# A change to a kernel

A Trainium2 kernel in raw Bass. Each change is traced through the code before it is run; then its result is given, and at the end why.

## The inputs

From the reference program:

~~~python
kernel_name = 'mk_seq_postln_d1_jaxref_r8_ede411'
_drawn_inputs = setup_inputs
def setup_inputs(seed: int=0):
    np.random.seed(seed)
    _w = jnp.asarray
    def _L0_attn_setup():
        import jax, jax.numpy as jnp
        import numpy as np
        IN_FEATURES = 256
        HEAD_NUM = 64
        D = IN_FEATURES // HEAD_NUM
        SCALE = float(np.sqrt(D))
        key = jax.random.key(seed)
        ks = jax.random.split(key, 9)
        F = IN_FEATURES
        x = jax.random.normal(ks[0], (4, 128, F), dtype=jnp.float32)
        w = lambda k: jax.random.normal(k, (F, F), dtype=jnp.float32) * 0.02
        b = lambda k: jax.random.normal(k, (F,), dtype=jnp.float32) * 0.01
        return {'x': x, 'Wq': w(ks[1]), 'bq': b(ks[2]), 'Wk': w(ks[3]), 'bk': b(ks[4]), 'Wv': w(ks[5]), 'bv': b(ks[6]), 'Wo': w(ks[7]), 'bo': b(ks[8])}
    _L0_attn_in = _L0_attn_setup()
    def _L0_ffn_setup():
        import jax, jax.numpy as jnp
        import numpy as np
        GROUP_SIZE = 64
        def ternary_quant(w_fp32, g=GROUP_SIZE):
            w = w_fp32.astype(jnp.bfloat16)
            w_g = w.reshape(-1, g)
            scale = jnp.clip(jnp.mean(jnp.abs(w_g), axis=-1, keepdims=True), 1e-08, None)
            q = jnp.clip(jnp.round(w_g / scale), -1, 1)
            w_hat = (q * scale).reshape(w.shape)
            return w + jax.lax.stop_gradient(w_hat - w)
        def rms_norm(x):
            eps = jnp.finfo(x.dtype).eps.astype(jnp.float32)
            xf = x.astype(jnp.float32)
            inv = jax.lax.rsqrt(jnp.mean(xf * xf, axis=-1, keepdims=True) + eps)
            return (xf * inv).astype(x.dtype)
        key = jax.random.key(seed)
        k1, k2, k3 = jax.random.split(key, 3)
        B, S, D = (2, 256, 256)
        H = 4 * D
        x = jax.random.normal(k1, (B, S, D), dtype=jnp.float32).astype(jnp.bfloat16)
        w_gate_up = jax.random.normal(k2, (2 * H, D), dtype=jnp.float32) * 0.02
        w_proj = jax.random.normal(k3, (D, H), dtype=jnp.float32) * 0.02
        return {'x': x, 'w_gate_up': w_gate_up, 'w_proj': w_proj}
    _L0_ffn_in = _L0_ffn_setup()
    _d = {'L0_attn_x': _L0_attn_in['x'], 'L0_attn_Wq': _L0_attn_in['Wq'], 'L0_attn_bq': _L0_attn_in['bq'], 'L0_attn_Wk': _L0_attn_in['Wk'], 'L0_attn_bk': _L0_attn_in['bk'], 'L0_attn_Wv': _L0_attn_in['Wv'], 'L0_attn_bv': _L0_attn_in['bv'], 'L0_attn_Wo': _L0_attn_in['Wo'], 'L0_attn_bo': _L0_attn_in['bo'], 'L0_ffn_w_gate_up': _L0_ffn_in['w_gate_up'], 'L0_ffn_w_proj': _L0_ffn_in['w_proj']}
    _x0 = _d['L0_attn_x']
    _d['L0_attn_x'] = jax.random.normal(jax.random.fold_in(jax.random.key(seed), 1), (4, 256, 256), dtype=_x0.dtype)
    del _x0
    return _d
def setup_inputs(seed=0):
    import zlib
    import numpy as np
    out = dict(_drawn_inputs(seed))
    spreads = {}
    factors = {'L0_attn_Wq': 8.0,
     'L0_attn_bq': 8.0,
     'L0_attn_Wk': 8.0,
     'L0_attn_bk': 64.0,
     'L0_attn_Wv': 7.458,
     'L0_attn_bv': 8.0,
     'L0_attn_Wo': 6.632,
     'L0_attn_bo': 26.852}
    for name, (base, spread) in spreads.items():
        noise = np.random.default_rng([zlib.crc32(name.encode()), seed]).standard_normal(out[name].shape)
        drawn = base * np.exp(spread * noise) if base else spread * noise
        out[name] = jnp.asarray(drawn.astype(out[name].dtype))
    for name, factor in factors.items():
        out[name] = (out[name] * factor).astype(out[name].dtype)
    return out
~~~

## The kernel

This version passes the check below. Parts that the changes do not touch are left out, as marked.

~~~python
from contextlib import ExitStack
import numpy as np
import concourse.bass as bass
from concourse import mybir
ALU = mybir.AluOpType
ACT = mybir.ActivationFunctionType
AX_X = mybir.AxisListType.X
F32 = mybir.dt.float32
F32R = mybir.dt.float32r
BF16 = mybir.dt.bfloat16
U16 = mybir.dt.uint16
P = 128
BANK = 512
LN_EPS = 1e-5
RMS_EPS = float(np.finfo(np.float32).eps)
SCALE_FLOOR = 1e-8
GROUP = 64
SIGN_BIT, MAGNITUDE_BITS, BF16_TWO = 0x8000, 0x7FFF, 0x4000
def post_norm_layer(nc: bass.Bass, x, xT, wq, bq, wk, bk, wv, bv, wo, bo, w_gu, w_proj, out):
    B, S, F = x.shape
    ROWS = B * S
    TILES = ROWS // P
    FK = F // P
    ST = S // P
    HEADS = 4
    HD = F // HEADS
    STEPS = B * HEADS
    GU_CHUNKS = w_gu.shape[1]
    PR_CHUNKS = w_proj.shape[1] * F // BANK
    CHUNKS = GU_CHUNKS + PR_CHUNKS
    H = GU_CHUNKS * BANK // FK // 2
    HK = H // P
    HJ = H // BANK
    SCORE_SCALE = 1.0 / float(np.sqrt(HEADS))
    with ExitStack() as ctx:
        def sb(name, shape, dt):
            return ctx.enter_context(nc.sbuf_tensor(name, shape, dt))
        def sem(name):
            return ctx.enter_context(nc.semaphore(name))
# ... lines 40 to 49 left out
        probs = sb("probs", [P, 3, ST, S], F32)
        probs_T = sb("probs_T", [P, 4, ST, S], F32)
# ... lines 52 to 59 left out
        w_raw = sb("w_raw", [P, GU_CHUNKS, BANK], F32)
        w_bf = sb("w_bf", [P, CHUNKS, BANK], BF16)
        w_abs = sb("w_abs", [P, CHUNKS, BANK], BF16)
        w_half = sb("w_half", [P, CHUNKS, BANK], BF16)
        s_half = sb("s_half", [P, 2, BANK], BF16)
        w_tern = sb("w_tern", [P, CHUNKS, BANK], BF16)
        w_fin = sb("w_fin", [P, CHUNKS, BANK], F32R)
        ident = sb("ident", [P, P], F32)
# ... lines 68 to 86 left out
        bank = [ctx.enter_context(nc.psum_tensor(f"bank{i}", [P, BANK], F32)) for i in range(8)]
        proj_bank = bank[0:2]
        score_bank = bank[2:4]
        trans_bank = bank[4:6]
# ... lines 91 to 93 left out
        in_xT = [sem("in_xT0"), sem("in_xT1")]
        in_wq, in_wk, in_wv, in_wo = sem("in_wq"), sem("in_wk"), sem("in_wv"), sem("in_wo")
        in_bias = sem("in_bias")
        in_bv, in_bo, in_x = sem("in_bv"), sem("in_bo"), sem("in_x")
        in_w = [sem(f"in_w{i}") for i in range(3)]
        consts = sem("consts")
        mean_ready = sem("mean_ready")
        bq_ready = sem("bq_ready")
        xbo_ready = sem("xbo_ready")
        proj_ready = sem("proj_ready")
        qk_ready = sem("qk_ready")
        v_ready = sem("v_ready")
# ... lines 106 to 110 left out
        pt_ready = sem("pt_ready")
        pt_even = sem("pt_even")
        pt_odd = sem("pt_odd")
        pv_done = sem("pv_done")
        feats_ready = sem("feats_ready")
# ... lines 116 to 122 left out
        x1T_lo_ready = sem("x1T_lo_ready")
        wb_ready = sem("wb_ready")
        bits_ready = sem("bits_ready")
        scale_ready = sem("scale_ready")
        mask_ready = sem("mask_ready")
        tern_ready = sem("tern_ready")
        ste_seq = sem("ste_seq")
        w_final = sem("w_final")
# ... lines 131 to 137 left out
        hT_lo_ready = sem("hT_lo_ready")
        y_ready = sem("y_ready")
# ... lines 140 to 146 left out
        groups = [(kind, half, i) for half in range(2)
                  for kind, i in (("q", 0), ("k", 0), ("v", 0), ("q", 1), ("k", 1), ("v", 1))]
        uses = groups[:6]
        fill = {}
        for n in range(1, STEPS):
            new = []
            if n <= 6:
                new.append(groups[5 + n])
            if n <= CHUNKS:
                new.append(("scale", n - 1, 0))
            fill[n] = list(range(len(uses), len(uses) + len(new)))
            uses += new
        freed, counts = [], {"qk": 0, "v": 0, "scale": 0}
        for kind, _, _ in uses:
            which = "qk" if kind in "qk" else kind
            counts[which] += 1
            freed.append(({"qk": qk_ready, "v": v_ready, "scale": scale_ready}[which], counts[which]))
        def use_of(kind, a, i):
            return uses.index((kind, a, i))
        def qk_value(kind, half, ct):
            return freed[use_of(kind, half, ct)][1]
        block = ctx.enter_context(nc.Block())
# ... lines 169 to 191 left out
        def _(act):
# ... lines 193 to 196 left out
            def take_qk(p):
# ... lines 198 to 203 left out
                else:
                    act.activation(k_T[:, ct, cols], proj_bank[p % 2][:, :], ACT.Identity,
                                   bias=bk_s[:, ct:ct + 1]).then_inc(qk_ready, 1)
            def exponentials(n):
                act.wait_ge(max_ready, n + 1)
                if n >= 3:
                    act.wait_ge(pt_ready, n - 2)
                for st in range(ST):
                    act.activation(probs[:, n % 3, st, :], score_bank[n % 2][:, st * S:(st + 1) * S],
                                   ACT.Exp, bias=neg_max[:, n, st:st + 1],
                                   accum_out=row_sum[:, n, st:st + 1]).then_inc(exp_done, 1)
            def take_pt(n):
                act.wait_ge(pt_ready, n + 1)
                if n >= 4:
                    act.wait_ge(pv_done, n // 2 - 1)
                act.copy(probs_T[:, n % 4, :, :].rearrange("p k s -> p (k s)"),
                         trans_bank[n % 2][:, :]).then_inc(pt_even, 1)
            def take_feats(b):
                act.wait_ge(pv_done, 2 * b + 2)
                if b >= 2:
                    act.wait_ge(attn_ready, b - 1)
                act.copy(feats_T[:, b % 2, :, :].rearrange("p k s -> p (k s)"),
                         feat_bank[:, :]).then_inc(feats_ready, 1)
            def split_x1T(b):
                act.wait_ge(x1T_ready, b + 1)
                act.copy(x1T_hi[:, :, b * S:(b + 1) * S],
                         attn_bank[:, :].rearrange("p (k s) -> p k s", k=FK)).then_inc(x1T_hi_ready, 1)
            def weights_bf16(c):
                act.wait_ge(in_w[c // 4], 16)
                act.copy(w_bf[:, c, :], w_raw[:, c % GU_CHUNKS, :]).then_inc(wb_ready, 1)
            act.wait_ge(in_bias, 32)
            act.wait_ge(bq_ready, 1)
            for p in range(6):
                if uses[p][0] in "qk":
                    take_qk(p)
                if p == 1:
                    weights_bf16(0)
            for n in range(STEPS + 4):
                if n >= 2 and n % 2 == 0 and n - 2 < STEPS:
                    take_pt(n - 2)
                if n < STEPS:
                    exponentials(n)
                if n + 1 < CHUNKS:
                    weights_bf16(n + 1)
                for p in fill.get(n, ()):
                    if uses[p][0] in "qk":
                        take_qk(p)
                if n >= 5 and (n - 5) % 4 == 0:
                    take_feats((n - 5) // 4)
                if n >= 8 and n % 4 == 0:
                    split_x1T((n - 8) // 4)
            def silu(i, j):
                act.wait_ge(gate_ready, 2 * i + j + 1)
                if i >= 2:
                    act.wait_ge(hT_ready, 2 * (i - 2) + j + 1)
                    act.wait_ge(sq_ready, i - 1)
                act.activation(h[:, i % 2, j, :], proj_bank[j][:, :], ACT.Silu).then_inc(silu_done, 1)
            def squares(i):
                act.wait_ge(h_ready, 2 * i + 2)
                if i >= 1:
                    act.wait_ge(sq_ready, i)
                act.activation(h_square[:, :], h[:, i % 2, :, :].rearrange("p j n -> p (j n)"),
                               ACT.Square, accum_out=sq_sum[:, i:i + 1]).then_inc(sq_ready, 1)
            def split_hT(i, j):
                act.wait_ge(hT_ready, 2 * i + j + 1)
                if i >= 2:
                    act.wait_ge(y_ready, i - 1)
                act.copy(hT_hi[:, i % 2, j, :], trans_bank[j][:, :]).then_inc(hT_hi_ready, 1)
            for i in range(TILES + 1):
                for j in range(HJ):
                    if i < TILES:
                        silu(i, j)
                    if i >= 1:
                        split_hT(i - 1, j)
                    if i == 0 and j == 0:
                        split_x1T(B - 1)
                if i < TILES:
                    squares(i)
        @block.vector
        def _(dve):
            dve.memset(group_mean[:, :], 0.0).then_inc(mean_ready, 1)
            dve.wait_ge(mean_ready, 1)
            for g in range(P // GROUP):
                part = slice(g * GROUP, (g + 1) * GROUP)
# ... lines 288 to 290 left out
            def take_v(p):
                _, half, i = uses[p]
                t = half * (TILES // 2) + 2 * i
                dve.wait_ge(proj_ready, p + 1)
                dve.wait_ge(in_bv, 32)
                dve.tensor_tensor(v_rows[:, t:t + 2, :].rearrange("p t n -> p (t n)"), proj_bank[p % 2][:, :],
                                  bv_s[:, :, :].rearrange("p t n -> p (t n)"), ALU.add).then_inc(v_ready, 1)
            def row_max(n):
                dve.wait_ge(scores_ready, n + 1)
                dve.tensor_reduce(neg_max[:, n, :], score_bank[n % 2][:, :].rearrange("p (t s) -> p t s", t=ST),
                                  AX_X, ALU.max, negate=True).then_inc(max_ready, 1)
            def normalise(n):
# ... lines 303 to 305 left out
                for st in range(ST):
                    pr = probs[:, n % 3, st, :]
                    dve.tensor_scalar(pr, pr, inv_sum[:, n, st:st + 1], None, ALU.mult).then_inc(norm_done, 1)
            def take_pt(n):
                dve.wait_ge(pt_ready, n + 1)
                if n >= 4:
                    dve.wait_ge(pv_done, n // 2 - 1)
                dve.tensor_copy(probs_T[:, n % 4, :, :].rearrange("p k s -> p (k s)"),
                                trans_bank[n % 2][:, :]).then_inc(pt_odd, 1)
            def weight_bits(c):
                dve.wait_ge(wb_ready, c + 1)
                wb = w_bf[:, c, :]
                dve.tensor_scalar(w_abs[:, c, :].bitcast(U16), wb.bitcast(U16), MAGNITUDE_BITS, None,
                                  ALU.bitwise_and).then_inc(bits_ready, 1)
                dve.wait_ge(bits_ready, 3 * c + 1)
                dve.tensor_scalar(w_half[:, c, :], w_abs[:, c, :], 0.5, None, ALU.mult).then_inc(bits_ready, 1)
                dve.tensor_scalar(wb.bitcast(U16), wb.bitcast(U16), SIGN_BIT, BF16_TWO,
                                  ALU.bitwise_and, ALU.bitwise_or).then_inc(bits_ready, 1)
            def ternary(c):
                p = use_of("scale", c, 0)
                dve.wait_ge(proj_ready, p + 1)
                if c >= 2:
                    dve.wait_ge(tern_ready, c - 1)
                dve.tensor_scalar(s_half[:, c % 2, :], proj_bank[p % 2][:, :], SCALE_FLOOR_BF16, 0.5,
                                  ALU.max, ALU.mult).then_inc(scale_ready, 1)
                dve.wait_ge(scale_ready, c + 1)
                dve.tensor_tensor(w_tern[:, c, :], w_abs[:, c, :], s_half[:, c % 2, :],
                                  ALU.is_gt).then_inc(mask_ready, 1)
                dve.wait_ge(mask_ready, c + 1)
                dve.tensor_tensor(w_tern[:, c, :], w_tern[:, c, :], s_half[:, c % 2, :],
                                  ALU.mult).then_inc(tern_ready, 1)
            def norm1(b):
                ts = range(b * ST, (b + 1) * ST)
                dve.wait_ge(attn_ready, b + 1)
# ... lines 340 to 354 left out
            def norm1_apply(b):
                dve.wait_ge(ln1_pow, b + 1)
                for st in range(ST):
                    t = b * ST + st
                    dve.tensor_scalar(x1_rows[:, t, :], x1_pre[:, st, :], ln1_mv[:, t, 0:1],
                                      ln1_rstd[:, t:t + 1], ALU.subtract, ALU.mult).then_inc(x1_ready, 1)
            def split_x1T(b):
                dve.wait_ge(x1T_hi_ready, b + 1)
                dve.tensor_tensor(x1T_lo[:, :, b * S:(b + 1) * S],
                                  attn_bank[:, :].rearrange("p (k s) -> p k s", k=FK),
                                  x1T_hi[:, :, b * S:(b + 1) * S].bitcast(F32),
                                  ALU.subtract).then_inc(x1T_lo_ready, 1)
            for p in range(6):
                if uses[p][0] == "v":
                    take_v(p)
                if p == 3:
                    weight_bits(0)
            for n in range(STEPS + 4):
                if n < STEPS:
                    row_max(n)
                if n >= 2 and n % 2 == 1 and n - 2 < STEPS:
                    take_pt(n - 2)
                if 1 <= n <= CHUNKS:
                    ternary(n - 1)
                if n + 1 < CHUNKS:
                    weight_bits(n + 1)
                for p in fill.get(n, ()):
                    if uses[p][0] == "v":
                        take_v(p)
                if n >= 6 and (n - 6) % 4 == 0:
                    norm1((n - 6) // 4)
                if n < STEPS:
                    normalise(n)
                if n >= 7 and (n - 7) % 4 == 0:
                    norm1_apply((n - 7) // 4)
                if n >= 8 and n % 4 == 0:
                    split_x1T((n - 8) // 4)
            def gated(i, j):
                dve.wait_ge(silu_done, 2 * i + j + 1)
                dve.wait_ge(up_ready, 2 * i + j + 1)
                dve.tensor_tensor(h[:, i % 2, j, :], score_bank[j][:, :], h[:, i % 2, j, :],
                                  ALU.mult).then_inc(h_ready, 1)
            def split_hT(i, j):
                dve.wait_ge(hT_hi_ready, 2 * i + j + 1)
                if i >= 2:
                    dve.wait_ge(y_ready, i - 1)
                dve.tensor_tensor(hT_lo[:, i % 2, j, :], trans_bank[j][:, :],
                                  hT_hi[:, i % 2, j, :].bitcast(F32), ALU.subtract).then_inc(hT_lo_ready, 1)
            def mean_square(i):
                dve.wait_ge(sq_ready, i + 1)
                dve.tensor_scalar(rms_ve[:, i:i + 1], sq_sum[:, i:i + 1], 1.0 / H, RMS_EPS,
                                  ALU.mult, ALU.add).then_inc(rms_seq, 1)
# ... lines 407 to 421 left out
            def norm2_apply(i):
                dve.wait_ge(ln2_pow, i + 1)
                dve.tensor_scalar(out_rows[:, i, :], z[:, i % 2, :], ln2_mv[:, i, 0:1], ln2_rstd[:, i:i + 1],
                                  ALU.subtract, ALU.mult).then_inc(out_ready, 1)
            for i in range(TILES + 2):
                for j in range(HJ):
                    if i < TILES:
                        gated(i, j)
                    if i == 0 and j == 0:
                        split_x1T(B - 1)
                    if 1 <= i <= TILES:
                        split_hT(i - 1, j)
                    if j == 0 and i >= 2:
                        norm2(i - 2)
                    if j == 1 and i >= 2:
                        norm2_apply(i - 2)
                if i < TILES:
                    mean_square(i)
        @block.gpsimd
        def _(pool):
            pool.memset(ident[:, :], 0.0).then_inc(consts, 1)
            pool.memset(half_pow[:, :], -0.5).then_inc(consts, 1)
            pool.wait_ge(consts, 2)
            pool.affine_select(out=ident[:, :], in_=ident[:, :], compare_op=ALU.not_equal, fill=1.0,
                               base=0, pattern=[[-1, P]], channel_multiplier=1).then_inc(consts, 1)
            def add_bo(b):
                xs = x_rows[:, b * ST:(b + 1) * ST, :]
                pool.tensor_tensor(xs, xs, bo_s[:, :, :], ALU.add).then_inc(xbo_ready, 1)
            def straight_through(c):
                t = w_tern[:, c, :]
                pool.wait_ge(tern_ready, c + 1)
                pool.wait_ge(bits_ready, 3 * c + 3)
                pool.tensor_tensor(t, t, w_half[:, c, :], ALU.subtract).then_inc(ste_seq, 1)
                pool.wait_ge(ste_seq, 2 * c + 1)
                pool.tensor_tensor(t, t, w_half[:, c, :], ALU.add).then_inc(ste_seq, 1)
                pool.wait_ge(ste_seq, 2 * c + 2)
                pool.tensor_tensor(w_fin[:, c, :], t, w_bf[:, c, :], ALU.mult).then_inc(w_final, 1)
            def ln1_power(b):
                pool.wait_ge(ln1_seq, 5 * b + 5)
                pool.tensor_tensor(ln1_rstd[:, b * ST:(b + 1) * ST], ln1_ve[:, b * ST:(b + 1) * ST],
                                   half_pow[:, 0:ST], ALU.pow).then_inc(ln1_pow, 1)
            pool.wait_ge(in_x, 16)
            pool.wait_ge(in_bo, 32)
            for c in range(CHUNKS):
                if c < B:
                    add_bo(c)
                if c % 4 == 2 and c >= 6:
                    ln1_power((c - 6) // 4)
                straight_through(c)
# ... lines 471 to 484 left out
        def _(pe):
            def fill_bank(p):
                kind, a, i = uses[p]
                if p >= 2:
                    pe.wait_ge(*freed[p - 2])
                ps = proj_bank[p % 2]
                if kind == "scale":
                    pe.wait_ge(bits_ready, 3 * a + 1)
# ... lines 493 to 517 left out
            def transposes(n):
                pe.wait_ge(norm_done, 2 * n + 2)
                if n >= 2:
                    pe.wait_ge(pt_odd if n % 2 else pt_even, n // 2)
                for k in range(ST):
                    for st in range(ST):
                        last = pe.transpose(trans_bank[n % 2][:, k * S + st * P:k * S + (st + 1) * P],
                                            probs[:, n % 3, st, k * P:(k + 1) * P], ident[:, :])
                last.then_inc(pt_ready, 1)
            def weighted_values(m):
                b, ct = m // 2, m % 2
                pe.wait_ge(pt_even, m + 1)
                pe.wait_ge(pt_odd, m + 1)
                pe.wait_ge(v_ready, b + 1)
                if ct == 0 and b >= 1:
                    pe.wait_ge(feats_ready, b)
                for k in range(ST):
                    for u in range(2):
# ... lines 536 to 559 left out
            def gate_up(i, j):
                b = i // ST
                pe.wait_ge(x1T_lo_ready, b + 1)
                for gu, ps, ready in ((0, proj_bank[j], gate_ready), (1, score_bank[j], up_ready)):
                    if i == 0:
                        pe.wait_ge(w_final, 4 * j + 2 * gu + 2)
                        if gu == 0:
                            pe.wait_ge(scale_ready, CHUNKS)
                        else:
                            pe.wait_ge(exp_done, 2 * STEPS)
                    elif gu == 0:
                        pe.wait_ge(silu_done, 2 * (i - 1) + j + 1)
# ... lines 572 to 580 left out
            def transpose_h(i, j):
                pe.wait_ge(h_ready, 2 * i + j + 1)
                if i >= 1:
                    pe.wait_ge(hT_lo_ready, 2 * (i - 1) + j + 1)
                else:
                    pe.wait_ge(pt_odd if j else pt_even, STEPS // 2)
                for u in range(BANK // P):
                    last = pe.transpose(trans_bank[j][:, u * P:(u + 1) * P], h[:, i % 2, j, u * P:(u + 1) * P],
                                        ident[:, :])
                last.then_inc(hT_ready, 1)
            def down(i):
                if i >= 2:
                    pe.wait_ge(z_ready, i - 1)
                for k in range(HK):
                    j, u = divmod(k, BANK // P)
                    if u == 0:
                        pe.wait_ge(hT_lo_ready, 2 * i + j + 1)
                    if i == 0 and k % 2 == 0:
                        pe.wait_ge(w_final, GU_CHUNKS + k // 2 + 1)
# ... lines 600 to 603 left out
                last.then_inc(y_ready, 1)
            pe.wait_ge(in_xT[0], 16)
            pe.wait_ge(in_wq, 16)
            for p in range(6):
                if p == 1:
                    pe.wait_ge(in_wk, 16)
                if p == 2:
                    pe.wait_ge(in_wv, 16)
                fill_bank(p)
            pe.wait_ge(consts, 3)
            pe.wait_ge(mean_ready, 1 + P // GROUP)
            for n in range(STEPS + 4):
                if n < STEPS:
                    scores(n)
                if n >= 3 and n % 2 == 1 and (n - 3) // 2 < STEPS // 2:
                    weighted_values((n - 3) // 2)
                if n == 1:
                    pe.wait_ge(in_xT[1], 16)
                for p in fill.get(n, ()):
                    fill_bank(p)
                if n >= 6 and (n - 6) % 4 == 0:
                    attention_out((n - 6) // 4)
                if 1 <= n <= STEPS:
                    transposes(n - 1)
                if n >= 8 and n % 4 == 0:
                    transpose_x1((n - 8) // 4)
            for i in range(TILES + 1):
                for j in range(HJ):
                    if i < TILES:
                        gate_up(i, j)
                    if i == 0 and j == 0:
                        transpose_x1(B - 1)
                    if i >= 1:
                        transpose_h(i - 1, j)
                if i >= 1:
                    down(i - 1)
def _bf16(value):
    bits = int(np.float32(value).view(np.uint32))
    bits = (bits + 0x7FFF + ((bits >> 16) & 1)) & 0xFFFF0000
    return float(np.uint32(bits).view(np.float32))
SCALE_FLOOR_BF16 = _bf16(SCALE_FLOOR)
def kernel(L0_attn_x, L0_attn_Wq, L0_attn_bq, L0_attn_Wk, L0_attn_bk, L0_attn_Wv, L0_attn_bv, L0_attn_Wo,
# ... lines 646 to 651 left out
    B, S, F = x.shape
    xT = _np.ascontiguousarray(x.reshape(B * S, F // 128, 128).transpose(2, 1, 0))
    gu = _np.asarray(L0_ffn_w_gate_up)
    H = gu.shape[0] // 2
    gu = gu.reshape(2, H // 512, 512, F // 128, 128).transpose(4, 1, 0, 3, 2)
    gu = _np.ascontiguousarray(gu.reshape(128, -1, 512))
    pr = _np.ascontiguousarray(_np.asarray(L0_ffn_w_proj).reshape(F, H // 128, 128).transpose(2, 1, 0))
# ... lines 659 to 663 left out
    args = [nc.dram_tensor(n, a.shape, _mybir.dt.from_np(a.dtype), kind="ExternalInput").ap()
            for n, a in arrays.items()]
    out = nc.dram_tensor("out_0_dram", (B, S, F), _mybir.dt.float32, kind="ExternalOutput").ap()
# ... lines 667 to 670 left out
~~~

## The check

Each version is built for the chip and then run in the instruction-level simulator with its race detector on. The run must end, and the outputs must be finite and agree with the reference within bounds. A version can fail by a data race, a semaphore race, a deadlock, NaN or inf, wrong values, a read of memory that it has not written, or a refusal by the build. The simulator fills memory that was never written with NaN and refuses most reads of bytes that still belong to an earlier tile.

## Change 1, to the kernel above

~~~diff
--- before.py
+++ after.py
@@ -47,7 +47,7 @@
         q_T = sb("q_T", [P, FK, ROWS], F32)
         k_T = sb("k_T", [P, FK, ROWS], F32)
         v_rows = sb("v_rows", [P, TILES, F], F32)
-        probs = sb("probs", [P, 3, ST, S], F32)
+        probs = sb("probs", [P, 4, ST, S], F32)
         probs_T = sb("probs_T", [P, 4, ST, S], F32)
         feats_T = sb("feats_T", [P, 2, FK, S], F32)
         x1_pre = sb("x1_pre", [P, ST, F], F32)
@@ -61,8 +61,8 @@
         w_bf = sb("w_bf", [P, CHUNKS, BANK], BF16)
         w_abs = sb("w_abs", [P, CHUNKS, BANK], BF16)
         w_half = sb("w_half", [P, CHUNKS, BANK], BF16)
-        s_half = sb("s_half", [P, 2, BANK], BF16)
-        w_tern = sb("w_tern", [P, CHUNKS, BANK], BF16)
+        s_half = sb("s_half", [P, 2, 2, BANK], BF16)
+        w_tern = sb("w_tern", [P, 4, 2, BANK], BF16)
         w_fin = sb("w_fin", [P, CHUNKS, BANK], F32R)
         ident = sb("ident", [P, P], F32)
         group_mean = sb("group_mean", [P, P], BF16)
@@ -109,8 +109,7 @@
         inv_ready = sem("inv_ready")
         norm_done = sem("norm_done")
         pt_ready = sem("pt_ready")
-        pt_even = sem("pt_even")
-        pt_odd = sem("pt_odd")
+        pt_taken = sem("pt_taken")
         pv_done = sem("pv_done")
         feats_ready = sem("feats_ready")
         attn_ready = sem("attn_ready")
@@ -123,6 +122,7 @@
         x1T_lo_ready = sem("x1T_lo_ready")
         wb_ready = sem("wb_ready")
         bits_ready = sem("bits_ready")
+        scale_read = sem("scale_read")
         scale_ready = sem("scale_ready")
         mask_ready = sem("mask_ready")
         tern_ready = sem("tern_ready")
@@ -144,23 +144,22 @@
         ln2_pow = sem("ln2_pow")
         out_ready = sem("out_ready")
         stored = sem("stored")
-        groups = [(kind, half, i) for half in range(2)
-                  for kind, i in (("q", 0), ("k", 0), ("v", 0), ("q", 1), ("k", 1), ("v", 1))]
-        uses = groups[:6]
-        fill = {}
-        for n in range(1, STEPS):
-            new = []
-            if n <= 6:
-                new.append(groups[5 + n])
-            if n <= CHUNKS:
-                new.append(("scale", n - 1, 0))
-            fill[n] = list(range(len(uses), len(uses) + len(new)))
-            uses += new
+        PAIRS = CHUNKS // 2
+        plan = {-1: [("q", 0, 0), ("k", 0, 0)], 0: [("q", 0, 1)], 1: [("k", 0, 1)], 2: [("v", 0, 0)],
+                4: [("v", 0, 1)], 5: [("q", 1, 0)], 6: [("k", 1, 0)], 8: [("q", 1, 1)], 9: [("k", 1, 1)],
+                10: [("v", 1, 0)], 12: [("v", 1, 1)]}
+        MEAN_STEP = [3, 5, 7, 9, 11, 13]
+        for q, n in enumerate(MEAN_STEP):
+            plan[n] = plan.get(n, []) + [("scale", 2 * q, 0), ("scale", 2 * q + 1, 0)]
+        uses, fill = [], {}
+        for n in sorted(plan):
+            fill[n] = range(len(uses), len(uses) + len(plan[n]))
+            uses += plan[n]
         freed, counts = [], {"qk": 0, "v": 0, "scale": 0}
         for kind, _, _ in uses:
             which = "qk" if kind in "qk" else kind
             counts[which] += 1
-            freed.append(({"qk": qk_ready, "v": v_ready, "scale": scale_ready}[which], counts[which]))
+            freed.append(({"qk": qk_ready, "v": v_ready, "scale": scale_read}[which], counts[which]))
         def use_of(kind, a, i):
             return uses.index((kind, a, i))
         def qk_value(kind, half, ct):
@@ -206,10 +205,10 @@
                                    bias=bk_s[:, ct:ct + 1]).then_inc(qk_ready, 1)
             def exponentials(n):
                 act.wait_ge(max_ready, n + 1)
-                if n >= 3:
-                    act.wait_ge(pt_ready, n - 2)
+                if n >= 4:
+                    act.wait_ge(pt_ready, n - 3)
                 for st in range(ST):
-                    act.activation(probs[:, n % 3, st, :], score_bank[n % 2][:, st * S:(st + 1) * S],
+                    act.activation(probs[:, n % 4, st, :], score_bank[n % 2][:, st * S:(st + 1) * S],
                                    ACT.Exp, bias=neg_max[:, n, st:st + 1],
                                    accum_out=row_sum[:, n, st:st + 1]).then_inc(exp_done, 1)
             def take_pt(n):
@@ -217,7 +216,7 @@
                 if n >= 4:
                     act.wait_ge(pv_done, n // 2 - 1)
                 act.copy(probs_T[:, n % 4, :, :].rearrange("p k s -> p (k s)"),
-                         trans_bank[n % 2][:, :]).then_inc(pt_even, 1)
+                         trans_bank[n % 2][:, :]).then_inc(pt_taken, 1)
             def take_feats(b):
                 act.wait_ge(pv_done, 2 * b + 2)
                 if b >= 2:
@@ -228,30 +227,16 @@
                 act.wait_ge(x1T_ready, b + 1)
                 act.copy(x1T_hi[:, :, b * S:(b + 1) * S],
                          attn_bank[:, :].rearrange("p (k s) -> p k s", k=FK)).then_inc(x1T_hi_ready, 1)
-            def weights_bf16(c):
-                act.wait_ge(in_w[c // 4], 16)
-                act.copy(w_bf[:, c, :], w_raw[:, c % GU_CHUNKS, :]).then_inc(wb_ready, 1)
-            act.wait_ge(in_bias, 32)
-            act.wait_ge(bq_ready, 1)
-            for p in range(6):
-                if uses[p][0] in "qk":
-                    take_qk(p)
-                if p == 1:
-                    weights_bf16(0)
-            for n in range(STEPS + 4):
-                if n >= 2 and n % 2 == 0 and n - 2 < STEPS:
-                    take_pt(n - 2)
-                if n < STEPS:
-                    exponentials(n)
-                if n + 1 < CHUNKS:
-                    weights_bf16(n + 1)
-                for p in fill.get(n, ()):
-                    if uses[p][0] in "qk":
-                        take_qk(p)
-                if n >= 5 and (n - 5) % 4 == 0:
-                    take_feats((n - 5) // 4)
-                if n >= 8 and n % 4 == 0:
-                    split_x1T((n - 8) // 4)
+            def weights_bf16(q):
+                act.wait_ge(in_w[q // 2], 16)
+                c = 2 * q % GU_CHUNKS
+                act.copy(w_bf[:, 2 * q:2 * q + 2, :], w_raw[:, c:c + 2, :]).then_inc(wb_ready, 1)
+            def take_scale(p):
+                c = uses[p][1]
+                act.wait_ge(proj_ready, p + 1)
+                if c >= 4:
+                    act.wait_ge(tern_ready, c // 2 - 1)
+                act.mul(s_half[:, c // 2 % 2, c % 2, :], proj_bank[p % 2][:, :], 0.5).then_inc(scale_read, 1)
             def silu(i, j):
                 act.wait_ge(gate_ready, 2 * i + j + 1)
                 if i >= 2:
@@ -269,16 +254,44 @@
                 if i >= 2:
                     act.wait_ge(y_ready, i - 1)
                 act.copy(hT_hi[:, i % 2, j, :], trans_bank[j][:, :]).then_inc(hT_hi_ready, 1)
-            for i in range(TILES + 1):
-                for j in range(HJ):
-                    if i < TILES:
-                        silu(i, j)
-                    if i >= 1:
-                        split_hT(i - 1, j)
-                    if i == 0 and j == 0:
-                        split_x1T(B - 1)
-                if i < TILES:
-                    squares(i)
+            act.wait_ge(in_bias, 32)
+            act.wait_ge(bq_ready, 1)
+            for p in fill[-1]:
+                take_qk(p)
+            weights_bf16(0)
+            for n in range(STEPS + 2 * TILES + 1):
+                g = n - STEPS
+                if 0 <= n - 3 < STEPS - 2:
+                    take_pt(n - 3)
+                if g == 1:
+                    take_pt(STEPS - 1)
+                if n < STEPS:
+                    exponentials(n)
+                for p in fill.get(n, ()):
+                    if uses[p][0] in "qk":
+                        take_qk(p)
+                for p in fill.get(n - 1, ()):
+                    if uses[p][0] == "scale":
+                        take_scale(p)
+                for q in range(1, PAIRS):
+                    if n == MEAN_STEP[q] - 2:
+                        weights_bf16(q)
+                if n >= 7 and (n - 7) % 4 == 0 and (n - 7) // 4 < B - 1:
+                    take_feats((n - 7) // 4)
+                if g == 2:
+                    take_feats(B - 1)
+                if n >= 10 and (n - 10) % 4 == 0 and (n - 10) // 4 < B - 1:
+                    split_x1T((n - 10) // 4)
+                if n == STEPS + 5:
+                    split_x1T(B - 1)
+                if 0 <= g < 2 * TILES:
+                    silu(g // 2, g % 2)
+                if g == 0:
+                    take_pt(STEPS - 2)
+                if g >= 1:
+                    split_hT((g - 1) // 2, (g - 1) % 2)
+                if g >= 2 and g % 2 == 0:
+                    squares((g - 2) // 2)
         @block.vector
         def _(dve):
             dve.memset(group_mean[:, :], 0.0).then_inc(mean_ready, 1)
@@ -306,34 +319,33 @@
                 for st in range(ST):
                     pr = probs[:, n % 3, st, :]
                     dve.tensor_scalar(pr, pr, inv_sum[:, n, st:st + 1], None, ALU.mult).then_inc(norm_done, 1)
-            def take_pt(n):
-                dve.wait_ge(pt_ready, n + 1)
-                if n >= 4:
-                    dve.wait_ge(pv_done, n // 2 - 1)
-                dve.tensor_copy(probs_T[:, n % 4, :, :].rearrange("p k s -> p (k s)"),
-                                trans_bank[n % 2][:, :]).then_inc(pt_odd, 1)
-            def weight_bits(c):
-                dve.wait_ge(wb_ready, c + 1)
-                wb = w_bf[:, c, :]
-                dve.tensor_scalar(w_abs[:, c, :].bitcast(U16), wb.bitcast(U16), MAGNITUDE_BITS, None,
-                                  ALU.bitwise_and).then_inc(bits_ready, 1)
-                dve.wait_ge(bits_ready, 3 * c + 1)
-                dve.tensor_scalar(w_half[:, c, :], w_abs[:, c, :], 0.5, None, ALU.mult).then_inc(bits_ready, 1)
-                dve.tensor_scalar(wb.bitcast(U16), wb.bitcast(U16), SIGN_BIT, BF16_TWO,
-                                  ALU.bitwise_and, ALU.bitwise_or).then_inc(bits_ready, 1)
-            def ternary(c):
-                p = use_of("scale", c, 0)
-                dve.wait_ge(proj_ready, p + 1)
-                if c >= 2:
-                    dve.wait_ge(tern_ready, c - 1)
-                dve.tensor_scalar(s_half[:, c % 2, :], proj_bank[p % 2][:, :], SCALE_FLOOR_BF16, 0.5,
-                                  ALU.max, ALU.mult).then_inc(scale_ready, 1)
-                dve.wait_ge(scale_ready, c + 1)
-                dve.tensor_tensor(w_tern[:, c, :], w_abs[:, c, :], s_half[:, c % 2, :],
-                                  ALU.is_gt).then_inc(mask_ready, 1)
-                dve.wait_ge(mask_ready, c + 1)
-                dve.tensor_tensor(w_tern[:, c, :], w_tern[:, c, :], s_half[:, c % 2, :],
-                                  ALU.mult).then_inc(tern_ready, 1)
+            def weight_bits(q, part):
+                cs = slice(2 * q, 2 * q + 2)
+                wb = w_bf[:, cs, :]
+                if part == 0:
+                    dve.wait_ge(wb_ready, q + 1)
+                    dve.tensor_scalar(w_abs[:, cs, :].bitcast(U16), wb.bitcast(U16), MAGNITUDE_BITS, None,
+                                      ALU.bitwise_and).then_inc(bits_ready, 1)
+                elif part == 1:
+                    dve.wait_ge(bits_ready, 3 * q + 1)
+                    dve.tensor_scalar(wb.bitcast(U16), wb.bitcast(U16), SIGN_BIT, BF16_TWO,
+                                      ALU.bitwise_and, ALU.bitwise_or).then_inc(bits_ready, 1)
+                    dve.tensor_scalar(w_half[:, cs, :], w_abs[:, cs, :], 0.5, None,
+                                      ALU.mult).then_inc(bits_ready, 1)
+            def ternary(q, part):
+                cs = slice(2 * q, 2 * q + 2)
+                sh, t = s_half[:, q % 2, :, :], w_tern[:, q % 4, :, :]
+                if part == 0:
+                    dve.wait_ge(scale_read, 2 * q + 2)
+                    dve.tensor_scalar(sh, sh, SCALE_FLOOR_BF16 / 2, None, ALU.max).then_inc(scale_ready, 1)
+                elif part == 1:
+                    dve.wait_ge(scale_ready, q + 1)
+                    if q >= 4:
+                        dve.wait_ge(w_final, q - 3)
+                    dve.tensor_tensor(t, w_abs[:, cs, :], sh, ALU.is_gt).then_inc(mask_ready, 1)
+                else:
+                    dve.wait_ge(mask_ready, q + 1)
+                    dve.tensor_tensor(t, t, sh, ALU.mult).then_inc(tern_ready, 1)
             def norm1(b):
                 ts = range(b * ST, (b + 1) * ST)
                 dve.wait_ge(attn_ready, b + 1)
@@ -364,31 +376,6 @@
                                   attn_bank[:, :].rearrange("p (k s) -> p k s", k=FK),
                                   x1T_hi[:, :, b * S:(b + 1) * S].bitcast(F32),
                                   ALU.subtract).then_inc(x1T_lo_ready, 1)
-            for p in range(6):
-                if uses[p][0] == "v":
-                    take_v(p)
-                if p == 3:
-                    weight_bits(0)
-            for n in range(STEPS + 4):
-                if n < STEPS:
-                    row_max(n)
-                if n >= 2 and n % 2 == 1 and n - 2 < STEPS:
-                    take_pt(n - 2)
-                if 1 <= n <= CHUNKS:
-                    ternary(n - 1)
-                if n + 1 < CHUNKS:
-                    weight_bits(n + 1)
-                for p in fill.get(n, ()):
-                    if uses[p][0] == "v":
-                        take_v(p)
-                if n >= 6 and (n - 6) % 4 == 0:
-                    norm1((n - 6) // 4)
-                if n < STEPS:
-                    normalise(n)
-                if n >= 7 and (n - 7) % 4 == 0:
-                    norm1_apply((n - 7) // 4)
-                if n >= 8 and n % 4 == 0:
-                    split_x1T((n - 8) // 4)
             def gated(i, j):
                 dve.wait_ge(silu_done, 2 * i + j + 1)
                 dve.wait_ge(up_ready, 2 * i + j + 1)
@@ -423,20 +410,54 @@
                 dve.wait_ge(ln2_pow, i + 1)
                 dve.tensor_scalar(out_rows[:, i, :], z[:, i % 2, :], ln2_mv[:, i, 0:1], ln2_rstd[:, i:i + 1],
                                   ALU.subtract, ALU.mult).then_inc(out_ready, 1)
-            for i in range(TILES + 2):
-                for j in range(HJ):
-                    if i < TILES:
-                        gated(i, j)
-                    if i == 0 and j == 0:
-                        split_x1T(B - 1)
-                    if 1 <= i <= TILES:
-                        split_hT(i - 1, j)
-                    if j == 0 and i >= 2:
-                        norm2(i - 2)
-                    if j == 1 and i >= 2:
-                        norm2_apply(i - 2)
-                if i < TILES:
-                    mean_square(i)
+            weight_bits(0, 0)
+            for n in range(STEPS + 2 * TILES + 4):
+                g = n - STEPS
+                tern = [q for q in range(PAIRS) if n == MEAN_STEP[q] + 2]
+                bits = [q for q in range(PAIRS) if n == MEAN_STEP[q] - 1]
+                if n < STEPS:
+                    row_max(n)
+                if n == 0:
+                    weight_bits(0, 1)
+                if 0 <= g < 2 * TILES:
+                    gated(g // 2, g % 2)
+                for q in tern:
+                    ternary(q, 0)
+                for q in bits:
+                    if q:
+                        weight_bits(q, 0)
+                for q in tern:
+                    ternary(q, 1)
+                for p in fill.get(n - 1, ()):
+                    if uses[p][0] == "v":
+                        take_v(p)
+                if n >= 8 and n % 4 == 0 and n // 4 - 2 < B - 1:
+                    norm1(n // 4 - 2)
+                if n == STEPS + 3:
+                    norm1(B - 1)
+                if n < STEPS:
+                    normalise(n)
+                for q in bits:
+                    if q:
+                        weight_bits(q, 1)
+                for q in tern:
+                    ternary(q, 2)
+                if n >= 9 and (n - 9) % 4 == 0 and (n - 9) // 4 < B - 1:
+                    norm1_apply((n - 9) // 4)
+                if n == STEPS + 3:
+                    norm1_apply(B - 1)
+                if n >= 10 and (n - 10) % 4 == 0 and (n - 10) // 4 < B - 1:
+                    split_x1T((n - 10) // 4)
+                if n == STEPS + 5:
+                    split_x1T(B - 1)
+                if 1 <= g <= 2 * TILES:
+                    split_hT((g - 1) // 2, (g - 1) % 2)
+                if g >= 2 and g % 2 == 0 and g // 2 - 1 < TILES:
+                    mean_square(g // 2 - 1)
+                if g >= 4 and g % 2 == 0 and g // 2 - 2 < TILES:
+                    norm2(g // 2 - 2)
+                if g >= 5 and g % 2 == 1 and (g - 5) // 2 < TILES:
+                    norm2_apply((g - 5) // 2)
         @block.gpsimd
         def _(pool):
             pool.memset(ident[:, :], 0.0).then_inc(consts, 1)
@@ -447,27 +468,34 @@
             def add_bo(b):
                 xs = x_rows[:, b * ST:(b + 1) * ST, :]
                 pool.tensor_tensor(xs, xs, bo_s[:, :, :], ALU.add).then_inc(xbo_ready, 1)
-            def straight_through(c):
-                t = w_tern[:, c, :]
-                pool.wait_ge(tern_ready, c + 1)
-                pool.wait_ge(bits_ready, 3 * c + 3)
-                pool.tensor_tensor(t, t, w_half[:, c, :], ALU.subtract).then_inc(ste_seq, 1)
-                pool.wait_ge(ste_seq, 2 * c + 1)
-                pool.tensor_tensor(t, t, w_half[:, c, :], ALU.add).then_inc(ste_seq, 1)
-                pool.wait_ge(ste_seq, 2 * c + 2)
-                pool.tensor_tensor(w_fin[:, c, :], t, w_bf[:, c, :], ALU.mult).then_inc(w_final, 1)
+            def straight_through(q, part):
+                cs = slice(2 * q, 2 * q + 2)
+                t = w_tern[:, q % 4, :, :]
+                if part == 0:
+                    pool.wait_ge(tern_ready, q + 1)
+                    pool.wait_ge(bits_ready, 3 * q + 3)
+                    pool.tensor_tensor(t, t, w_half[:, cs, :], ALU.subtract).then_inc(ste_seq, 1)
+                elif part == 1:
+                    pool.wait_ge(ste_seq, 2 * q + 1)
+                    pool.tensor_tensor(t, t, w_half[:, cs, :], ALU.add).then_inc(ste_seq, 1)
+                else:
+                    pool.wait_ge(ste_seq, 2 * q + 2)
+                    pool.tensor_tensor(w_fin[:, cs, :], t, w_bf[:, cs, :], ALU.mult).then_inc(w_final, 1)
             def ln1_power(b):
                 pool.wait_ge(ln1_seq, 5 * b + 5)
                 pool.tensor_tensor(ln1_rstd[:, b * ST:(b + 1) * ST], ln1_ve[:, b * ST:(b + 1) * ST],
                                    half_pow[:, 0:ST], ALU.pow).then_inc(ln1_pow, 1)
             pool.wait_ge(in_x, 16)
             pool.wait_ge(in_bo, 32)
-            for c in range(CHUNKS):
-                if c < B:
-                    add_bo(c)
-                if c % 4 == 2 and c >= 6:
-                    ln1_power((c - 6) // 4)
-                straight_through(c)
+            add_bo(0)
+            for q in range(PAIRS):
+                straight_through(q, 0)
+                straight_through(q, 1)
+                if q % 2 == 0 and q >= 2:
+                    ln1_power(q // 2 - 1)
+                straight_through(q, 2)
+                if q + 1 < B:
+                    add_bo(q + 1)
             for b in range(2, B):
                 ln1_power(b)
             for i in range(TILES):
@@ -489,7 +517,7 @@
                     pe.wait_ge(*freed[p - 2])
                 ps = proj_bank[p % 2]
                 if kind == "scale":
-                    pe.wait_ge(bits_ready, 3 * a + 1)
+                    pe.wait_ge(bits_ready, 3 * (a // 2) + 1)
                     last = pe.matmul(ps[:, :], group_mean[:, :], w_abs[:, a, :], start=True, stop=True)
                 elif kind == "v":
                     for u in range(2):
@@ -518,7 +546,7 @@
             def transposes(n):
                 pe.wait_ge(norm_done, 2 * n + 2)
                 if n >= 2:
-                    pe.wait_ge(pt_odd if n % 2 else pt_even, n // 2)
+                    pe.wait_ge(pt_taken, n - 1)
                 for k in range(ST):
                     for st in range(ST):
                         last = pe.transpose(trans_bank[n % 2][:, k * S + st * P:k * S + (st + 1) * P],
@@ -526,8 +554,7 @@
                 last.then_inc(pt_ready, 1)
             def weighted_values(m):
                 b, ct = m // 2, m % 2
-                pe.wait_ge(pt_even, m + 1)
-                pe.wait_ge(pt_odd, m + 1)
+                pe.wait_ge(pt_taken, 2 * m + 2)
                 pe.wait_ge(v_ready, b + 1)
                 if ct == 0 and b >= 1:
                     pe.wait_ge(feats_ready, b)
@@ -562,9 +589,9 @@
                 pe.wait_ge(x1T_lo_ready, b + 1)
                 for gu, ps, ready in ((0, proj_bank[j], gate_ready), (1, score_bank[j], up_ready)):
                     if i == 0:
-                        pe.wait_ge(w_final, 4 * j + 2 * gu + 2)
+                        pe.wait_ge(w_final, 2 * j + gu + 1)
                         if gu == 0:
-                            pe.wait_ge(scale_ready, CHUNKS)
+                            pe.wait_ge(scale_read, CHUNKS)
                         else:
                             pe.wait_ge(exp_done, 2 * STEPS)
                     elif gu == 0:
@@ -583,60 +610,73 @@
                 if i >= 1:
                     pe.wait_ge(hT_lo_ready, 2 * (i - 1) + j + 1)
                 else:
-                    pe.wait_ge(pt_odd if j else pt_even, STEPS // 2)
+                    pe.wait_ge(pt_taken, STEPS - 1 + j)
                 for u in range(BANK // P):
                     last = pe.transpose(trans_bank[j][:, u * P:(u + 1) * P], h[:, i % 2, j, u * P:(u + 1) * P],
                                         ident[:, :])
                 last.then_inc(hT_ready, 1)
-            def down(i):
-                if i >= 2:
+            def down(i, j):
+                if j == 0 and i >= 2:
                     pe.wait_ge(z_ready, i - 1)
-                for k in range(HK):
-                    j, u = divmod(k, BANK // P)
-                    if u == 0:
-                        pe.wait_ge(hT_lo_ready, 2 * i + j + 1)
-                    if i == 0 and k % 2 == 0:
-                        pe.wait_ge(w_final, GU_CHUNKS + k // 2 + 1)
+                elif j == 0:
+                    pe.wait_ge(*((feats_ready, B), (x1T_lo_ready, B))[i])
+                pe.wait_ge(hT_lo_ready, 2 * i + j + 1)
+                for u in range(BANK // P):
+                    k = j * (BANK // P) + u
+                    if i == 0 and k % 4 == 0:
+                        pe.wait_ge(w_final, GU_CHUNKS // 2 + k // 4 + 1)
                     for part in (hT_lo, hT_hi):
                         last = pe.matmul(y_bank[i % 2][:, 0:F], part[:, i % 2, j, u * P:(u + 1) * P],
                                          w_fin[:, GU_CHUNKS + k // 2, (k % 2) * F:(k % 2 + 1) * F],
                                          start=(k == 0 and part is hT_lo), stop=(k == HK - 1 and part is hT_hi))
-                last.then_inc(y_ready, 1)
+                if j == HJ - 1:
+                    last.then_inc(y_ready, 1)
             pe.wait_ge(in_xT[0], 16)
             pe.wait_ge(in_wq, 16)
-            for p in range(6):
+            for p in fill[-1]:
                 if p == 1:
                     pe.wait_ge(in_wk, 16)
-                if p == 2:
-                    pe.wait_ge(in_wv, 16)
                 fill_bank(p)
-            pe.wait_ge(consts, 3)
-            pe.wait_ge(mean_ready, 1 + P // GROUP)
-            for n in range(STEPS + 4):
+            for n in range(STEPS + 2 * TILES + 2):
+                g = n - STEPS
                 if n < STEPS:
                     scores(n)
-                if n >= 3 and n % 2 == 1 and (n - 3) // 2 < STEPS // 2:
-                    weighted_values((n - 3) // 2)
-                if n == 1:
-                    pe.wait_ge(in_xT[1], 16)
+                if 0 <= g < 2 * TILES:
+                    gate_up(g // 2, g % 2)
                 for p in fill.get(n, ()):
+                    if p == use_of("v", 0, 0):
+                        pe.wait_ge(in_wv, 16)
+                    if p == use_of("q", 1, 0):
+                        pe.wait_ge(in_xT[1], 16)
+                    if p == use_of("scale", 0, 0):
+                        pe.wait_ge(mean_ready, 1 + P // GROUP)
                     fill_bank(p)
-                if n >= 6 and (n - 6) % 4 == 0:
-                    attention_out((n - 6) // 4)
-                if 1 <= n <= STEPS:
-                    transposes(n - 1)
-                if n >= 8 and n % 4 == 0:
-                    transpose_x1((n - 8) // 4)
-            for i in range(TILES + 1):
-                for j in range(HJ):
-                    if i < TILES:
-                        gate_up(i, j)
-                    if i == 0 and j == 0:
-                        transpose_x1(B - 1)
-                    if i >= 1:
-                        transpose_h(i - 1, j)
-                if i >= 1:
-                    down(i - 1)
+                if n == 2:
+                    pe.wait_ge(consts, 3)
+                if 0 <= n - 2 < STEPS and n - 2 != STEPS - 1:
+                    transposes(n - 2)
+                if g == 0:
+                    transposes(STEPS - 1)
+                if n >= 4 and n % 2 == 0 and n // 2 - 2 < STEPS // 2 - 1:
+                    weighted_values(n // 2 - 2)
+                if g == 1:
+                    weighted_values(STEPS // 2 - 1)
+                if n >= 7 and (n - 7) % 4 == 0 and (n - 7) // 4 < B - 1:
+                    attention_out((n - 7) // 4)
+                if g == 2:
+                    attention_out(B - 1)
+                if n >= 9 and (n - 9) % 4 == 0 and (n - 9) // 4 < B - 1:
+                    transpose_x1((n - 9) // 4)
+                if g == 4:
+                    transpose_x1(B - 1)
+                if 1 <= g <= 2 * TILES:
+                    transpose_h((g - 1) // 2, (g - 1) % 2)
+                if g >= 2 and g % 2 == 0 and g != 4:
+                    down(g // 2 - 1, 0)
+                if g == 5:
+                    down(1, 0)
+                if g >= 3 and g % 2 == 1:
+                    down((g - 3) // 2, 1)
 def _bf16(value):
     bits = int(np.float32(value).view(np.uint32))
     bits = (bits + 0x7FFF + ((bits >> 16) & 1)) & 0xFFFF0000
~~~

### Trace

1. Hunks, in order.
 - `probs` grows from 3 slots to 4. `s_half` becomes `[P, 2, 2, BANK]` and `w_tern` becomes `[P, 4, 2, BANK]`.
 - `pt_even`/`pt_odd` merge into `pt_taken`. `scale_read` is added.
 - `uses`/`fill` are rebuilt from `plan` and `MEAN_STEP`; scale uses now free through `scale_read`.
 - ACT: `exponentials` takes slot `n % 4` and waits `pt_ready` for `n - 3`. `take_pt` is all on ACT. `weights_bf16` works in pairs, `take_scale` is new, and the loop is merged.
 - DVE: `take_pt` is removed, `weight_bits` and `ternary` work in pairs and parts, and the loop is merged.
 - Pool: `straight_through` works in pairs.
 - PE: new waits in `fill_bank`, `transposes`, `weighted_values`, `gate_up`, `transpose_h`; `down` is split by j; the loop is merged.

2. Space. B=4, S=256, F=256 give STEPS=16, TILES=8, ST=2, GU_CHUNKS=8, PR_CHUNKS=4, CHUNKS=12, PAIRS=6. Per partition `probs` adds 2048 bytes, `s_half` adds 2048 (2048 to 4096), and `w_tern` drops 4096 (12288 to 8192). The net is zero, so this does not affect fit.

3. Users of `probs`. The writer is `act.activation(probs[:, n % 4, st, :]`. The hunk around DVE `normalise` keeps, as context, `pr = probs[:, n % 3, st, :]`. The hunk around `transposes` ends before its read, and that line stays `probs[:, n % 3, st, k * P:(k + 1) * P]`. Do the three agree?
 - n = 0, 1, 2: all use slots 0, 1, 2.
 - n = 3: exp writes slot 3; `normalise(3)` scales slot 0; `transposes(3)` reads slot 0.
 - n = 4: exp writes slot 0; normalise and transpose use slot 1.
 - n = 7: exp 3, the others 1. n = 12, 13, 14: all agree again. n = 15: exp 3, the others 0.
 Slot 3 is written and never read. Steps 3 to 11 and step 15 transpose another step's data.

4. Does this mismatch appear first as a race? The exposed pair is `exponentials(m)` writing a slot that `transposes(t)` reads with t near m.
 - m=4 against t=3, slot 0. `exponentials(4)` waits only `pt_ready` >= 1, and `take_pt(1)` ahead of it waits 2, so it does not wait for t=3. In the other direction, uses are numbered q00 0, k00 1, q01 2, k01 3, v00 4, scale0 5, scale1 6, v01 7, q10 8, scale2 9, scale3 10, k10 11, scale4 12, scale5 13, q11 14, k11 15, scale6 16, scale7 17, v10 18. PE reaches `transposes(3)` at n=5, after `fill_bank(8)`, which waits `freed[6]` = `scale_read` 2. That comes from `take_scale(6)` on ACT at n=4, behind `exponentials(4)`. ACT is strict FIFO by the Trainium skill's ScalarE/VectorE queue statement, so the read follows the write.
 - m=5, t=4: PE n=6, `fill_bank(11)` waits `scale_read` 3, taken at ACT n=6, after exp 5.
 - m=6, t=5: PE n=7, `fill_bank(12)` waits `scale_read` 4, ACT n=6, after exp 6.
 - m=8, t=6: PE n=8, `fill_bank(14)` waits `scale_read` 5, ACT n=8, after exp 8.
 - m=9, t=7: PE n=9, `fill_bank(17)` waits `qk_ready` 8 from use 15, ACT n=9, after exp 9.
 - m=10, t=8: PE n=10, `fill_bank(18)` waits `scale_read` 7, ACT n=10, after exp 10.
 Each such read is ordered after the wrong write.

5. In-place `normalise` against ACT and PE. `normalise(3)` touches slot 0 before `row_max(4)` in DVE order, and `exponentials(4)` waits `max_ready` 5 from that `row_max`. `normalise(4)` on slot 1 likewise precedes `row_max(5)`, which gates exp 5. These orders rest on the strict FIFO of VectorE rather than on a semaphore of the normalise itself, so a small doubt about the race detector remains. Against PE: ACT runs `take_pt(n-3)` before `exponentials(n)`, so `transposes(n-3)` has finished reading slot n % 3 before exp n; the lines of `normalise` that wait on exp n are left out.

6. Values. `transposes(3)` finds slot 0 holding exp of step 4, written after `normalise(3)`, so it is raw: no `inv_sum` has been applied, and it belongs to batch 0 head-step 4, which is the first step of batch 1. `probs_T` then multiplies that by batch 0's values. Row sums of raw exponentials are at least 1 and not normalised. Steps 9, 10 and 11 read older slots, and step 15 reads slot 0, last written for step 12. Exponentials are bounded by 1 through `neg_max`, so everything remains finite. All slots 0 to 2 were written earlier, so no unwritten read arises.

7. Scale path. `take_scale` reads PSUM and writes bf16 to SBUF, legal for ScalarE. Halving in bf16 then `max` with `SCALE_FLOOR_BF16 / 2` equals the old max-then-half. Slot `c // 2 % 2` is reused at c=4 behind `tern_ready` >= 1, whose increment is the last read of pair 0. `w_tern` slot 0 is reused at q=4 behind `w_final` >= 1. Both close.

8. Weight bits. The in-place sign op and `w_half` both follow `bits_ready` 3q+1. `straight_through` waits 3q+3, covering all three. `fill_bank` for scale chunk a waits `3 * (a // 2) + 1`. These agree. `wb_ready` now counts to 6; the reload of `w_raw` is in left-out lines, so its count cannot be tested. A wait of 4 would be met at ACT n=7, ahead of `weights_bf16(4)` at n=9.

9. Deadlock at the seam. ACT at g=0 runs `take_pt(13)`, `silu(0,0)`, `take_pt(14)`; at g=1 `take_pt(15)`. PE at g=0 runs `gate_up(0,0)`, then `transposes(15)` waiting `pt_taken` 14, which `take_pt(13)` supplies before silu. `transpose_h(0,0)` waits 15 and `weighted_values(7)` waits 16; both are supplied. `gate_up` waits `scale_read` 12, reached at ACT n=14, and `w_final` up to 4 of 6. `down(0,0)` waits `feats_ready` 4, from ACT g=2 after PE's g=1 values. No cycle is found in printed lines.

10. Weighing. Ordering and counts appear complete, apart from the small doubt in step 5. The certain fault on every schedule is the slot mismatch of step 3: ten of sixteen attention steps use the wrong, often unnormalised, probabilities. Attention feeds the residual and norm with enlarged weights, so finite outputs that differ from the reference are the forecast.

Verdict before the run: it gives wrong values (chance of passing: 2 in 100).

### Result

The version deadlocked.

~~~text
DeadlockException: Deadlock detected!
simulate(): machine quiescent with 25 timeline(s) still parked — deadlock:
  core 0 I-1063: parked on SemWait { wait: SyncWait { sync_type: semaphore, id: 139, ant_name: Some("scale_read"), wait_mode: sem_ge_imm, wait_value: Some(3), wait_reg: None }, receive_overhead_ns: 29 }
  core 0 I-143: parked on SemWait { wait: SyncWait { sync_type: semaphore, id: 117, ant_name: Some("proj_ready"), wait_mode: sem_ge_imm, wait_value: Some(12), wait_reg: None }, receive_overhead_ns: 8 }
  core 0 I-480: parked on SemWait { wait: SyncWait { sync_type: semaphore, id: 120, ant_name: Some("scores_ready"), wait_mode: sem_ge_imm, wait_value: Some(8), wait_reg: None }, receive_overhead_ns: 7 }
[cut]
~~~

## Trying a fix

The message, cut after three waits, shows `scale_read` 3, `proj_ready` 12 and `scores_ready` 8. By the new plan use 9 is scale2 and use 11 is k10. PE at n=6 runs `fill_bank(11)`, which waits `freed[9]`, `scale_read` 3. ACT at n=6 runs `take_qk(11)`, which waits `proj_ready` 12, before the added `fill.get(n - 1, ())` loop reaches `take_scale(9)`. Each waits for the other; DVE stands in `row_max(7)`. ACT must empty the banks in order of use, so the older step's loop goes first. Uses 14 and 12 would lock alike at n=8; the swap mends both. Trace step 3's slot mismatch is a separate certain fault: `normalise` and `transposes` still take `n % 3`, and need `n % 4`.

~~~diff
--- before.py
+++ after.py
@@ -268,10 +268,10 @@
                 if n < STEPS:
                     exponentials(n)
+                for p in fill.get(n - 1, ()):
+                    if uses[p][0] == "scale":
+                        take_scale(p)
                 for p in fill.get(n, ()):
                     if uses[p][0] in "qk":
                         take_qk(p)
-                for p in fill.get(n - 1, ()):
-                    if uses[p][0] == "scale":
-                        take_scale(p)
                 for q in range(1, PAIRS):
                     if n == MEAN_STEP[q] - 2:
@@ -318,5 +318,5 @@
                 dve.wait_ge(inv_ready, n + 1)
                 for st in range(ST):
-                    pr = probs[:, n % 3, st, :]
+                    pr = probs[:, n % 4, st, :]
                     dve.tensor_scalar(pr, pr, inv_sum[:, n, st:st + 1], None, ALU.mult).then_inc(norm_done, 1)
             def weight_bits(q, part):
@@ -551,5 +551,5 @@
                     for st in range(ST):
                         last = pe.transpose(trans_bank[n % 2][:, k * S + st * P:k * S + (st + 1) * P],
-                                            probs[:, n % 3, st, k * P:(k + 1) * P], ident[:, :])
+                                            probs[:, n % 4, st, k * P:(k + 1) * P], ident[:, :])
                 last.then_inc(pt_ready, 1)
             def weighted_values(m):
~~~

ACT now reads uses 9 and 10 before 11, and 12 and 13 before 14, so every `freed[p - 2]` is met without needing use p itself. With all three users on `n % 4`, `exponentials(n)` waits for `transposes(n - 4)`, the last reader of its slot. No count or space changes. The seam counts close on recounting. The left-out reload of `w_raw` remains a risk: a `wb_ready` wait above 4 would deadlock at `weights_bf16(4)`. It likely waits for 4, so a pass is expected. Chance of passing: 86 in 100.

The patched version passed the check.

The run confirms the three hunks together: the check ends with matching values; the patched version was not run on a chip. It cures the fault: `take_scale` now takes its banks in use order. No wait is added, and no part of the change is given up. The `n % 4` hunks were not run apart from the swap, so the wrong values they prevent are unproven by a run. The forecast guessed at a left-out wait on `wb_ready`; the pass rules out a deadlock there.

## Why change 1 failed

The rule comes from the code: in-order queues and `freed[p - 2]`. An engine that takes two uses of the shared banks must take the earlier one before it waits for a later one that needs the freed bank. In the old kernel DVE freed the scale banks, so no `take_qk` stood ahead of that take in the same queue. A chip would hang too; the Trainium skill's page on debugging hangs names unsatisfiable semaphore waits as a cause.

The trace in hindsight. Step 9 went wrong. It tested only the seam at g=0 to 2 and wrote "No cycle is found in printed lines", leaving the earlier trips unwalked for deadlock. Step 4 already held the deciding fact: "`fill_bank(11)` waits `scale_read` 3, taken at ACT n=6". It assumed that ACT reaches that take, without reading what stands ahead of it in the ACT loop. The orders that step 4 lists from trip 6 on are therefore never reached.

The slot mismatch of step 3 is real, with ten steps affected, but the run stopped before any output. Its wrong values were never run, and the patched version does not have it. Step 6 also mislabels step 4 as "batch 0 head-step 4"; it is the first step of batch 1. Step 10's "Ordering and counts appear complete" falls with step 9, and so does its forecast of finite outputs, since the run never ended.

To carry over. When a change moves the reader that frees a shared bank onto an engine that also takes later uses of that bank, walk that engine's order in every trip: before it waits for use p it must have taken every use up to p - 2 that falls to it, since PE fills the banks in order.
